# A change to a kernel

A Trainium2 kernel in raw Bass. Each change is traced through the code before it is run; then its result is given, and at the end why.

## The inputs

The reference program's inputs, by name, type and shape:

~~~text
L0_attn_hidden_states: float32 [2, 512, 256]
L0_attn_Wq: float32 [256, 256]
L0_attn_Wk: float32 [256, 64]
L0_attn_Wv: float32 [256, 64]
L0_attn_Wo: float32 [256, 256]
L0_ffn_w_gate_up: float32 [2048, 256]
L0_ffn_w_down: float32 [256, 1024]
L1_attn_W_in: float32 [768, 256]
L1_attn_b_in: float32 [768]
L1_attn_W_out: float32 [256, 256]
L1_attn_b_out: float32 [256]
L1_ffn_router_w: float32 [256, 8]
L1_ffn_gate_w: float32 [8, 256, 512]
L1_ffn_up_w: float32 [8, 256, 512]
L1_ffn_down_w: float32 [8, 512, 256]
~~~

## The kernel

This version passes the check below. Parts that the changes do not touch are left out, as marked.

~~~python
from contextlib import ExitStack
import numpy as np
import concourse.bass as bass
from concourse import mybir
ALU = mybir.AluOpType
ACT = mybir.ActivationFunctionType
F32 = mybir.dt.float32
BF16 = mybir.dt.bfloat16
F32R = mybir.dt.float32r
I32 = mybir.dt.int32
AX = mybir.AxisListType.X
P = 128
B, S, D = 2, 512, 256
TOK = B * S
NT = TOK // P
TB = S // P
KD = D // P
# ... lines 18 to 20 left out
INTER = 1024
NI = INTER // P
E, EI = 8, 512
KE = EI // P
EW = 2 * KD * EI + KE * D
MT = TOK // P + E - 1
SLOTS = MT * P
SPLIT = 3
WARM_UP = 18
ROWS_WARM, TILE_WARM = 4, 8
NSTACK = 6
KS = NSTACK * HD
KM = KS + SPLIT
RW = D + 4
TOKEN_COL, PROB_COL = D, D + 1
XR = TOK // P
# ... lines 37 to 42 stand in the diff
UNITS = B * KVH
STEPS = UNITS * TB
ROT = D // 2
def const_columns():
    widths = [("ident", P), ("before", P), ("ones", P), ("cos0", TB * 8), ("sin0e", TB * 4), ("sin0o", TB * 4),
              ("cos1", TB * ROT), ("sin1e", TB * ROT // 2), ("sin1o", TB * ROT // 2),
              ("desc", E), ("full", NT), ("lower", E * E), ("tile_id", MT), ("token", NT)]
    at, out = 0, {}
    for name, w in widths:
        out[name] = (at, w)
        at += w
    return out, at
def constants():
    cols, width = const_columns()
    c = np.zeros((P, width), np.float32)
    def put(name, a):
        lo, w = cols[name]
        c[:, lo:lo + w] = np.asarray(a, np.float32).reshape(-1, w) if np.asarray(a).size != w else np.ravel(a)
    def angles(dim):
        inv = (np.float32(1.0) / np.float32(10000.0) ** (np.arange(0, dim, 2, dtype=np.float32) / np.float32(dim)))
        pos = np.arange(S, dtype=np.float32)
        f = (pos[:, None] * inv[None, :]).astype(np.float32)
        return f.reshape(TB, P, dim // 2).transpose(1, 0, 2)
    p = np.arange(P)
    put("ident", np.eye(P))
    put("before", (p[:, None] < p[None, :]).astype(np.float32))
    put("ones", np.ones((P, P)))
    a = angles(HD // 2)
    put("cos0", np.repeat(np.cos(a), 2, axis=-1).reshape(P, -1))
    put("sin0e", -np.sin(a).reshape(P, -1))
    put("sin0o", np.sin(a).reshape(P, -1))
    a = angles(ROT)
    put("cos1", np.repeat(np.cos(a), 2, axis=-1).reshape(P, -1))
    put("sin1e", -np.sin(a).reshape(P, -1))
    put("sin1o", np.sin(a).reshape(P, -1))
    e = np.arange(E)
    put("desc", E - e)
# ... lines 80 to 86 stand in the diff
    r.view(np.int32)[:, TOKEN_COL] = TOK
    return r
SCORES_OF = ((0, 4), (4, 9), (9, 13), (13, 16))
STACK_ORDER = (8, 0, 1, 9, 2, 3, 4, 5, 6, 7)
SLACK, AHEAD = 2, 16
class Clock:
    PE = {"prob": .22, "score": .22, "values": .9, "stack_T": .45, "gate": .65, "up": .65, "down": .43, "heads_norm": .43, "max_rows": .22,
          "attn_T": .43, "wo": 1.7, "wo_half": 1.7, "rows_T": .43, "logits": 3.4}
    AFTER = .07
    ROWS_MOVED = 3.7
    def __init__(self):
        self.now = {"pe": 0., "act": 0., "dve": 0.}
        self.done = {}
    def needs(self, item):
        kind = item[0]
# ... lines 102 to 109 left out
        if kind in ("gate", "up", "down"):
            bank = {"gate": "bank6", "up": "bank7"}.get(kind, "bank" + str(6 + item[1] % 2))
# ... lines 112 to 116 left out
        if kind in ("stack_T", "attn_T", "wo", "rows_T", "logits"):
            return [("misc",)]
        return []
    def start(self, item):
        return max([self.now["pe"]] + [self.done.get(k, 0.) for k in self.needs(item)])
    def other(self, engine, time, what, since=0.):
        self.now[engine] = max(self.now[engine], since + self.AFTER) + time
        self.done[what] = self.now[engine] + self.AFTER
    def run(self, item):
        kind = item[0]
        if kind in self.PE:
# ... lines 128 to 147 left out
        elif kind in ("heads_norm", "wo"):
            self.other("dve", {"heads_norm": .8, "wo": 1.3}[kind], ("misc",), t)
        elif kind in ("stack_T", "attn_T", "rows_T", "logits"):
            self.other("act", {"stack_T": .9, "logits": .1}.get(kind, .48), ("misc",), t)
# ... lines 152 to 155 left out
        elif kind in ("slots", "norm_sums", "norm_root"):
            self.other("dve", {"slots": .55, "norm_sums": 1.2, "norm_root": .7}[kind], (kind,))
def attention_plan():
    fill = []
    for b in range(B):
# ... lines 161 to 165 left out
    total = sum(cost[f[0]] for f in fill)
    spent = 0
    after = {}
# ... lines 169 to 173 left out
    for n, (to, of) in enumerate(((3, 0), (4, 0), (5, 1))):
# ... lines 175 to 185 left out
    last = B - 1
# ... lines 187 to 222 left out
    def put(item, pace):
        while fill and (spent < pace - SLACK or spent < pace + AHEAD and clock.start(item) > clock.now["pe"] + 0.1
                        and clock.start(fill[0]) < clock.start(item) - 0.1):
            clock.run(fill[0])
            emit()
        clock.run(item)
        plan.append(item)
    for n in range(STEPS):
# ... lines 231 to 235 left out
        for hh in range(GR):
            pace = start + (total - start) * (GR * n + hh + 1) / (GR * STEPS)
# ... lines 238 to 246 left out
                items.append(("max_parts", u + 1))
            for item in items + after.pop((n, hh), []):
                put(item, pace)
    while fill:
        emit()
    plan += [("values", STEPS - 1)] + end
    assert not after
    return plan
def side_work(i):
    return {0: [("norm", 1)], 1: [("sum", 1)], 2: [("branch", 2)], 3: [("branch", 3)]}.get(i, [])
def two_gated_blocks(nc, x_in, wqkv_in, wo_in, wgu_in, wdn_in, win_in, bin_in, wout_in, bout_in,
                     router_in, experts_in, const_in, empty_in, out):
    cols, cwidth = const_columns()
# ... lines 260 to 266 stand in the diff
        def sem(name):
            return ctx.enter_context(nc.semaphore(name))
        def two_views(name, shape, parts):
            with nc.sbuf_tensor(name, shape, F32) as whole:
                pass
            assert sum(words for words, _ in parts) == int(np.prod(shape[1:]))
            return [whole] + [sb(f"{name}_{n}", [P, words], dt) for n, (words, dt) in enumerate(parts)]
        x = sb("x", [P, NT, D])
        xn, x_high0, w_high_rest = two_views("xn", [P, NT, RW], [(TB * RW, F32R), (TB * RW, F32R)])
        xnT, x_low_words = two_views("xnT", [P, KD, TOK], [(KD * TOK, F32R)])
        gx = sb("gx", [P, NT, D])
        Wm, _, x_high1, _ = two_views("experts", [P, E * EW], [(QK_AT, F32), (KD * S, F32R), (E * EW - QK_AT - KD * S, F32)])
        Sa, _, w_low_words, _ = two_views("shared", [P, 10240], [(WGU_AT, F32), (2 * KD * INTER, F32R), (10240 - WGU_AT - 2 * KD * INTER, F32)])
        late, w_high_words = two_views("late_weights", [P, 3 * INTER], [(3 * INTER, F32R)])
        wl0 = sb("wl0", [P, 1280])
        win = late[:, 0:6 * D].rearrange("p (k n) -> p k n", k=KD)
        wout = late[:, 6 * D:8 * D].rearrange("p (k n) -> p k n", k=KD)
        bin_b = late[:, 8 * D:11 * D]
        bout_b = late[:, 11 * D:12 * D]
# ... lines 286 to 291 left out
        xsT = sb("xsT", [P, 2, D])
# ... lines 293 to 296 left out
        smi = sb("smi", [P, NT], I32)
        tile_e = sb("tile_e", [P, MT], I32)
        tiles_n = sb("tiles_n", [P, 1], I32)
# ... lines 300 to 304 left out
        def slot_row(i, lo=0, hi=RW):
            a = i % XR
            if a < 3:
                return xs[:, a, lo:hi]
            return late[:, (a - 3) * RW + lo:(a - 3) * RW + hi]
# ... lines 310 to 324 left out
        qs = in_experts(8192).bitcast(BF16).rearrange("p (b h s) -> p b h s", b=B, h=HEADS)
        ks = in_experts(2048).bitcast(BF16).rearrange("p (b h s) -> p b h s", b=B, h=KVH)
        hT = in_experts(NI * S).rearrange("p (i s) -> p i s", i=NI)
        assert at[0] == QK_AT
        qk = in_experts(NT * QKH * HD).rearrange("p (j n) -> p j n", j=NT)
        vaug = in_experts(NT * KVH * VW).rearrange("p (j g c) -> p j g c", j=NT, g=KVH)
        an = in_experts(TB * D).rearrange("p (t n) -> p t n", t=TB)
        anT = in_experts(KD * S).rearrange("p (k s) -> p k s", k=KD)
        oTs = xs[:].rearrange("p a n -> p (a n)")[:, 0:S]
        mrow = in_experts(512).bitcast(BF16).rearrange("p (a s) -> p a s", a=2)
        late_expert = at[0] // EW
        stack_words = in_experts(TB * QKH * KS // 2)
        stack = stack_words.bitcast(BF16).rearrange("p (n c) -> p n c", c=KS)
        probs = Sa[:, 0:4096].rearrange("p (a h s) -> p a h s", a=2, h=GR)
        wgu = Sa[:, WGU_AT:WGU_AT + 2 * KD * INTER].rearrange("p (k n) -> p k n", k=KD)
        wdn = Sa[:, 8192:10240].rearrange("p (i n) -> p i n", i=NI)
        rot_a = gx[:, 0:5, :].rearrange("p a b -> p (a b)")
# ... lines 342 to 349 stand in the diff
        ytanh = bin_b[:, 2 * D:3 * D]
        squares = wl0[:, 1024:1280]
        hm = wl0[:, 0:1024].rearrange("p (a n) -> p a n", a=2)
        def w_high(k, lo, hi):
            if (k, lo // INTER) == (KD - 1, 1):
                return w_high_rest[:, lo - INTER:hi - INTER]
            return w_high_words[:, 2 * INTER * k + lo:2 * INTER * k + hi]
        def w_low(k, lo, hi):
            return w_low_words[:, 2 * INTER * k + lo:2 * INTER * k + hi]
        def x_high(b, k):
            return (x_high1 if b else x_high0)[:, S * k:S * k + S]
        def x_low(b, k):
            return x_low_words[:, TOK * k + S * b:TOK * k + S * b + S]
        weight_pieces = [(k, INTER * half) for half in range(2) for k in range(KD)]
        ps = ctx.enter_context(nc.psum_tensor("ps", [P, 8, 512], F32))
        misc = ps[:, 5, :]
        miscb = misc.bitcast(BF16)
        x_in_s = [sem(f"x_loaded{b}") for b in range(B)]
        names = ("acol_psum acol_ready act_step attn_T_ready bias_added branch_free branch_psum branch_ready "
                 "const_loaded cos1 counts down_ready down_tanh dve_step e_down e_gate e_gated e_h e_tanh e_up "
# ... lines 370 to 388 stand in the diff
            return u // KVH, u % KVH, r // TB, r % TB
        bank_use = {}
        uses = {2: 0, 3: 0, 6: 0, 7: 0}
        misc_use = {}
        end_bank = {("attn_T", B - 1, 1): 2, ("wo", B - 1, 0): 0, ("wo", B - 1, 1): 1, ("rows_T", B - 1, 0): 0, ("rows_T", B - 1, 1): 1,
                    ("logits", B - 1): 2}
        end_use = {it: n for n, it in enumerate(end_bank)}
        for it in plan:
            if it in end_bank:
                continue
            if it[0] in ("gate", "up") and it[2] == 0:
                b_ = (2 if it[1] == 2 else 6) + int(it[0] == "up")
            elif it[0] == "down" and it[2] == 0:
# ... lines 402 to 431 left out
        def tiles_from(eng, n_tiles, i, tile, drain):
            if i == MT:
                drain(i)
                return
            with eng.If(n_tiles > i):
                tile(i)
                tiles_from(eng, n_tiles, i + 1, tile, drain)
            with eng.Else():
                drain(i)
        def place_in_stack(a, h0=0, h1=QKH):
            return stack.rearrange("p (j h) c -> p j h c", j=TB)[:, :, h0:h1, HD * a:HD * a + HD]
        def prepare(b, stage, eng, ops, chain):
# ... lines 444 to 455 left out
            if stage == 0:
                eng.wait_ge(s["qk_copied"], 2 * (b + 1))
# ... lines 458 to 460 left out
                ops.tensor_tensor(ta, rot, angle("cos0", 8, [P, TB, QKH, 8]), ALU.mult)
                ops.tensor_tensor(tbp[:, :, :, :, 0], pair[:, :, :, :, 1], angle("sin0e", 4, shape4), ALU.mult)
                chain(ops.tensor_tensor(tbp[:, :, :, :, 1], pair[:, :, :, :, 0], angle("sin0o", 4, shape4), ALU.mult))
                chain(ops.tensor_tensor(rot, ta, tb, ALU.add))
# ... lines 465 to 479 left out
        def inverse_root(j0, j1, stage, ops, chain):
            v, y, t = st1[:, 0, j0:j1], st1[:, 4, j0:j1], st1[:, 1, j0:j1]
            if stage == 0:
                chain(ops.tensor_scalar(y.bitcast(I32), v.bitcast(I32), -0.5, float(0x5F3759DF), ALU.mult, ALU.add))
            else:
                chain(ops.tensor_tensor(t, y, y, ALU.mult))
                if ops is nc.gpsimd:
                    chain(ops.tensor_tensor(t, t, v, ALU.mult))
                    chain(ops.tensor_scalar(t, t, -0.5, 1.5, ALU.mult, ALU.add))
                    chain(ops.tensor_tensor(y, y, t, ALU.mult))
                else:
                    chain(ops.scalar_tensor_tensor(t, t, -0.5, v, ALU.mult, ALU.mult))
                    chain(ops.scalar_tensor_tensor(y, t, 1.5, y, ALU.add, ALU.mult))
# ... lines 493 to 498 left out
        def _(sp):
            sp.dma_start(x[:, 0:TB, :], x_in[:, 0:TB, :]).then_inc(x_in_s[0], 16)
            sp.dma_start(cst[:, 0:early_c], const_in[:, 0:early_c]).then_inc(s["const_loaded"], 16)
            sp.dma_start(wqkv, wqkv_in).then_inc(s["wqkv_loaded"], 16)
            sp.dma_start(x[:, TB:NT, :], x_in[:, TB:NT, :]).then_inc(x_in_s[1], 16)
            sp.dma_start(wgu, wgu_in).then_inc(s["wgu_loaded"], 16)
            sp.dma_start(wdn, wdn_in).then_inc(s["wdn_loaded"], 16)
            sp.dma_start(wo, wo_in).then_inc(s["wo_loaded"], 16)
            sp.dma_start(cst[:, early_c:cwidth], const_in[:, early_c:cwidth]).then_inc(s["late_loaded"], 16)
            sp.dma_start(router[:], router_in).then_inc(s["late_loaded"], 16)
            sp.dma_start(xs_dram.rearrange("(i p) d -> p i d", p=P),
                         empty_in.rearrange("p (o d) -> p o d", o=1).to_broadcast([P, MT, RW])).then_inc(s["slots_emptied"], 16)
            for u in range(UNITS):
                b, g = divmod(u, KVH)
                sp.wait_ge(s["misc_free"], misc_use[("max_rows", u)] + 1)
                for part in range(SPLIT):
                    sp.dma_start(qs[KS + part:KS + part + 1, b, GR * g:GR * g + GR, :],
                                 mrow[GR * part:GR * part + GR, u % 2, :]).then_inc(row_sem[u % 2], 16)
            sp.wait_ge(s["up_ready"], B * NI)
            for dst, src in ((win, win_in), (wout, wout_in), (bin_b, bin_in.partition_broadcast(P)), (bout_b, bout_in.partition_broadcast(P))):
                sp.dma_start(dst, src).then_inc(s["layer1_loaded"], 16)
            def expert_here(e):
                sp.wait_ge(exp_loaded[e], 16)
                sp.sem_inc(s["experts_here"], 1)
            def load_rows(i):
                sp.dma_start(slot_row(i), xs_dram[P * i:P * i + P, :]).then_inc(x_sem[i % XR], 16)
            sp.wait_ge(s["wo_ready"], B * TB // 2)
            for e in range(E):
                if e == late_expert:
                    sp.wait_ge(s["qT_psum"], KD)
                    sp.wait_ge(s["ksum_sq"], 1)
# ... lines 530 to 535 stand in the diff
                        load_rows(i)
                    for a in range(FIRST_EXPERTS):
# ... lines 538 to 547 stand in the diff
            sp.wait_ge(s["tile_experts"], 1)
# ... lines 549 to 561 stand in the diff
            pool.wait_ge(s["vone"], 1)
            nc.gpsimd.memset(vaug[:, :, :, HD:HD + 1], 1.0).then_inc(s["vone"], 1)
            pool.wait_ge(s["vone"], 2)
            nc.gpsimd.memset(ks[KS:P, :, :, :], 1.0).then_inc(s["vone"], 1)
            pool.wait_ge(s["vone"], 3)
            def lower_weights(piece):
                k, lo = weight_pieces[piece]
                pool.wait_ge(s["w_high_ready"], piece + 1)
                w = wgu[:, k, lo:lo + INTER]
                nc.gpsimd.tensor_tensor(w_low(k, lo, lo + INTER), w, w_high(k, lo, lo + INTER).bitcast(F32), ALU.subtract).then_inc(s["w_low_ready"], 1)
            def lower_rows(b):
                for k in range(KD):
                    pool.wait_ge(s["x_high_ready"], KD * b + k + 1)
                    pool.wait_ge(s["qkv_psum"], TB * (b + 1))
                    xk = xnT[:, k, S * b:S * b + S]
                    nc.gpsimd.tensor_tensor(x_low(b, k), xk, x_high(b, k).bitcast(F32), ALU.subtract).then_inc(s["x_low_ready"], 1)
# ... lines 578 to 590 left out
            def key_times_value(b):
                pool.wait_ge(s["rope_q"], b + 1)
                nc.gpsimd.tensor_tensor(kv[:, TB * b:TB * b + TB, :], qkv1[b][:, :, D:2 * D], qkv1[b][:, :, 2 * D:3 * D], ALU.mult
                                        ).then_inc(s["kv_ready"], 1)
            pool.wait_ge(s["qkv1_copied"], 1)
            pool.wait_ge(s["layer1_loaded"], 64)
            nc.gpsimd.tensor_tensor(qkv1[0][:, 1, :], qkv1[0][:, 1, :], bin_b, ALU.add).then_inc(s["bias_added"], 1)
            pool.wait_ge(s["bias_added"], 1)
            key_times_value(0)
            key_norms(0, pool, nc.gpsimd, chain)
            pool.sem_inc(s["norm_ready"], 1)
            pool.wait_ge(s["slots"], 1)
            pool.wait_ge(s["slots_emptied"], 16)
            pool.wait_ge(s["rows_norm"], 2 * NT)
            for j in range(NT):
                nc.gpsimd.indirect_dma_start(
# ... lines 607 to 630 stand in the diff
            def chain(ins):
                steps[0] += 1
                ins.then_inc(s["act_step"], 1)
                act.wait_ge(s["act_step"], steps[0])
            def apply_norm(b):
                act.wait_ge(s["std_ready"], B + b + 1)
                act.wait_ge(s["up_ready"], NI)
                for j in range(TB * b, TB * b + TB):
                    nc.scalar.activation(xn[:, j, 0:D], x[:, j, :], ACT.Identity, scale=st1[:, 4, j:j + 1], bias=st1[:, 5, j:j + 1]
                                         ).then_inc(s["rows_norm"], 1)
            for k in range(KD):
                act.wait_ge(s["xnT_psum"], k + 1)
                nc.scalar.activation(xnT[:, k, 0:S], ps[:, k, :], ACT.Copy).then_inc(s["xnT_ready"], 1)
            def projections(b):
                lo = 4 - 4 * b
                act.wait_ge(s["qkv_psum"], TB * (b + 1))
                for c in range(2):
                    nc.scalar.activation(qk[:, TB * b + 2 * c:TB * b + 2 * c + 2, :], ps[:, lo + 2 * c:lo + 2 * c + 2, 0:QKH * HD],
                                         ACT.Copy).then_inc(s["qk_copied"], 1)
# ... lines 650 to 655 left out
            def round_rows(b, k):
                act.wait_ge(s["xnT_ready"], KD * (b + 1))
                nc.scalar.activation(x_high(b, k), xnT[:, k, S * b:S * b + S], ACT.Copy).then_inc(s["x_high_ready"], 1)
# ... lines 659 to 665 left out
            act.wait_ge(s["xnT_psum"], B * KD)
# ... lines 667 to 671 left out
            def key_squares(b):
                for j in range(TB * b, TB * b + TB):
                    act.wait_ge(s["rope_q"], b + 1)
                    chain(nc.scalar.activation(squares, qkv1[b][:, j % TB, D:2 * D], ACT.Square, accum_out=st1[:, 2, j:j + 1]))
                nc.scalar.activation(st1[:, 3, TB * b:TB * b + TB], st1[:, 2, TB * b:TB * b + TB], ACT.Copy).then_inc(s["ksum_sq"], 1)
            for it in plan:
                kind = it[0]
                if kind == "qkv1" and it[1:] == (1, 2):
                    act.wait_ge(s["qkv1_psum"], 2)
                    act.wait_ge(s["stack_T"], 10 * B)
                    nc.scalar.activation(qkv1[0][:, 1, :], qkv1_bank(1).rearrange("p a n -> p (a n)")[:, 0:3 * D], ACT.Copy
                                         ).then_inc(s["qkv1_copied"], 1)
# ... lines 684 to 686 left out
                elif kind == "prob":
                    _, n, hh = it
                    act.wait_ge(s["prob_ready"], 4 * n + hh + 1)
# ... lines 690 to 701 left out
                elif kind == "norm_apply" and it[1] < B - 1:
# ... lines 703 to 720 left out
                elif kind == "down" and it[2] == NI - 1:
# ... lines 722 to 727 left out
                    nc.scalar.activation(gated[:, j % 2, 0:D], ps[:, 6 + j % 2, 0:D], ACT.Tanh, scale=0.25).then_inc(s["down_tanh"], 1)
# ... lines 729 to 741 left out
            def q_copy(n):
                b, k = divmod(n, KD)
                act.wait_ge(s["qT_psum"], n + 1)
                nc.scalar.activation(xnT[:, k, S * b:S * b + S], ps[:, q_bank[n], :], ACT.Copy).then_inc(s["qT_ready"], 1)
            def xsT_copy(i):
                act.wait_ge(s["xs_T"], i + 1)
                if i >= 2:
                    act.wait_ge(s["e_up"], i - 1)
                nc.scalar.activation(xsT[:, i % 2, :], ps[:, 4, 0:D], ACT.Copy).then_inc(s["xsT_ready"], 1)
# ... lines 751 to 755 left out
            def result_tanh(k):
                act.wait_ge(s["y_half"], k + 1)
                if k:
                    act.wait_ge(s["y_ready"], k)
                nc.scalar.activation(ytanh, ysb[:, k % 2, :], ACT.Tanh).then_inc(s["y_tanh"], 1)
            def tile(i):
# ... lines 762 to 767 left out
                if i + 1 < MT:
# ... lines 769 to 775 left out
            for n in range(B * KD):
# ... lines 777 to 779 left out
            for i in range(SURE):
                tile(i)
            n_tiles = act.value_load(tiles_n[0:1, 0:1], min_val=SURE, max_val=MT)
            tiles_from(act, n_tiles, SURE, tile, rest)
        @block.vector
        def _(dve):
# ... lines 786 to 797 left out
            def norm_root(b, stage):
# ... lines 799 to 802 left out
                if stage == 3:
                    nc.vector.scalar_tensor_tensor(st1[:, 5, j0:j1], mv[:, j0:j1, 0], -1.0, st1[:, 4, j0:j1], ALU.mult, ALU.mult
                                                   ).then_inc(s["std_ready"], 1)
            def apply_norm(layer, b):
                dve.wait_ge(s["std_ready"], B * layer + b + 1)
                for j in range(TB * b, TB * b + TB):
                    nc.vector.tensor_scalar(xn[:, j, 0:D], x[:, j, :], st1[:, 4, j:j + 1], st1[:, 5, j:j + 1], ALU.mult, ALU.add
                                            ).then_inc(s["rows_norm"], 1)
            for b in range(B):
# ... lines 812 to 818 left out
            for k in range(KD):
                dve.wait_ge(s["xnT_psum"], KD + k + 1)
                nc.vector.tensor_copy(xnT[:, k, S:2 * S], ps[:, KD + k, :]).then_inc(s["xnT_ready"], 1)
            def qkv1_bias(j):
                dve.wait_ge(s["qkv1_psum"], j + 1)
                if j == 0:
                    dve.wait_ge(s["stack_T"], 10 * B)
                nc.vector.tensor_tensor(qkv1[j // TB][:, j % TB, :], qkv1_bank(j).rearrange("p a n -> p (a n)")[:, 0:3 * D], bin_b, ALU.add
                                        ).then_inc(s["qkv1_ready"], 1)
            def rope1(b):
                r2 = qkv1[b][:, :, 0:2 * D].rearrange("p j (q n) -> p j q n", q=2)
# ... lines 830 to 839 left out
                dve.wait_ge(s["qkv1_ready"], biased(TB * b + TB - 1))
                dve.wait_ge(s["bias_added"], 1)
                nc.vector.tensor_tensor(ta, rot, angle("cos1", [P, TB, 2, ROT]), ALU.mult)
                nc.vector.tensor_tensor(tbp[:, :, :, :, 0], pair[:, :, :, :, 1], angle("sin1e", half), ALU.mult)
                chain(nc.vector.tensor_tensor(tbp[:, :, :, :, 1], pair[:, :, :, :, 0], angle("sin1o", half), ALU.mult))
                nc.vector.tensor_tensor(rot, ta, tb, ALU.add).then_inc(s["rope_q"], 1)
# ... lines 846 to 848 left out
            for it in plan:
# ... lines 850 to 864 left out
                elif kind == "slots":
                    to, of = it[1:]
                    dve.wait_ge(s["parts_in"], B)
                    nc.vector.tensor_copy(place_in_stack(to, 0, HEADS), place_in_stack(of, 0, HEADS)).then_inc(s["slots_copied"], 1)
                elif kind == "norm_sums":
                    _, b, c = it
                    dve.wait_ge(s["x1_part"], TB // 2 * b + c + 1)
# ... lines 872 to 874 left out
                elif kind == "norm_apply" and it[1] == B - 1:
# ... lines 876 to 887 left out
                elif kind == "gated":
# ... lines 889 to 894 left out
                    nc.vector.scalar_tensor_tensor(gated[:, c % 2, :], tanh_g[:, c % 2, :], 1.0, ps[:, bk, :], ALU.add, ALU.mult
                                                   ).then_inc(free_sem[bk], 1)
                elif kind == "hidden":
# ... lines 898 to 905 left out
                    nc.vector.tensor_tensor(hT[:, i, :], gated[:, c % 2, :], ps[:, bk, :], ALU.mult).then_inc(free_sem[bk], 1)
                    dve.wait_ge(free_sem[bk], n + 1)
                elif kind == "down" and it[2] == NI - 1:
                    j = it[1]
                    dve.wait_ge(s["down_tanh"], j + 1)
                    if j == 0:
                        dve.wait_ge(s["parts_done"], B)
                    bk, n = bank_use[("down", j)]
                    nc.vector.scalar_tensor_tensor(gx[:, j, :], gated[:, j % 2, 0:D], 1.0, ps[:, bk, 0:D], ALU.add, ALU.mult
# ... lines 915 to 921 left out
                elif kind == "heads_norm":
# ... lines 923 to 930 left out
                    nc.vector.tensor_tensor(an[:, :, 64 * g:64 * g + 64].rearrange("p t (h c) -> p t h c", h=GR),
                                            o4[:, :, :, 0:HD], r.to_broadcast([P, TB, GR, HD]), ALU.mult).then_inc(s["misc_free"], 1)
                elif kind == "wo":
# ... lines 934 to 940 left out
                    t = gx[:, j:j + 2, :].rearrange("p j n -> p (j n)")
                    xx = x[:, j:j + 2, :].rearrange("p j n -> p (j n)")
                    bank, read, value = place(it)
                    nc.vector.tensor_tensor(t, t, bank, ALU.mult).then_inc(read, 1)
                    dve.wait_ge(read, value)
                    nc.vector.scalar_tensor_tensor(xx, t, 0.25, xx, ALU.mult, ALU.add).then_inc(s["x1_part"], 1)
# ... lines 947 to 950 left out
                elif kind == "routing_start":
                    dve.wait_ge(s["late_loaded"], 32)
                    nc.vector.tensor_copy(xn[:, :, TOKEN_COL:TOKEN_COL + 1].bitcast(I32), const("token").rearrange("p (j o) -> p j o", o=1))
# ... lines 954 to 962 left out
            dve.wait_ge(*place(("logits", B - 1))[1:])
# ... lines 964 to 968 left out
            chain(nc.vector.tensor_tensor(l3, l3, desc, ALU.mult))
            chain(nc.vector.tensor_reduce(t83, l3, AX, ALU.max))
            chain(nc.vector.tensor_tensor(oh3, desc, t83.to_broadcast([P, NT, E]), ALU.is_equal))
            for level in range(2):
                chain(nc.vector.tensor_tensor(before_tile(level + 1), before_tile(level), before_tile(level, 1 << level), ALU.add))
            nc.vector.tensor_tensor(before_tile(3), before_tile(2), before_tile(2, 4), ALU.add).then_inc(s["onehot"], 1)
# ... lines 975 to 985 left out
            chain(nc.vector.tensor_reduce(tiles.rearrange("p (e o) -> p e o", o=1), big, AX, ALU.add))
            chain(nc.vector.tensor_tensor(big, const("lower").rearrange("p (e k) -> p e k", e=E),
                                          tiles.rearrange("p (o k) -> p o k", o=1).to_broadcast([P, E, E]), ALU.mult))
            chain(nc.vector.tensor_reduce(base.rearrange("p (e o) -> p e o", o=1), big, AX, ALU.add))
            nc.vector.tensor_tensor(end, base, tiles, ALU.add)
            chain(nc.vector.tensor_scalar_mul(base, base, float(P)))
            c3 = cnt[:, 0:64].rearrange("p (j e) -> p j e", j=NT)
            chain(nc.vector.tensor_tensor(l3, c3, base.rearrange("p (o e) -> p o e", o=1).to_broadcast([P, NT, E]), ALU.add))
            chain(nc.vector.tensor_tensor(l3, l3, oh3, ALU.mult))
            t8b = rsum[:, 0:NT]
            chain(nc.vector.tensor_reduce(t8b.rearrange("p (j o) -> p j o", o=1), l3, AX, ALU.add))
            nc.vector.tensor_copy(smi[:], t8b).then_inc(s["slots"], 1)
            te = tanh_g[:, 0, 0:MT * E].rearrange("p (i e) -> p i e", i=MT)
            tr = tanh_g[:, 0, 256:256 + MT]
            chain(nc.vector.tensor_tensor(te, const("tile_id").rearrange("p (i o) -> p i o", o=1).to_broadcast([P, MT, E]),
                                          end.rearrange("p (o e) -> p o e", o=1).to_broadcast([P, MT, E]), ALU.is_ge))
            chain(nc.vector.tensor_reduce(tr.rearrange("p (i o) -> p i o", o=1), te, AX, ALU.add))
            nc.vector.tensor_scalar_min(tile_e[:], tr, float(E - 1))
            nc.vector.tensor_copy(tiles_n[:], end[:, E - 1:E]).then_inc(s["tile_experts"], 1)
            def sum_tiles(b):
# ... lines 1006 to 1008 left out
                for j in range(j0 + 1, j0 + TB):
                    ins = nc.vector.scalar_tensor_tensor(kv[:, j0, :], kv[:, j, :], st1[:, 4, j:j + 1], kv[:, j0, :], ALU.mult, ALU.add)
# ... lines 1011 to 1013 left out
            def scaled_output(b):
# ... lines 1015 to 1017 left out
                for k in range(KD):
                    nc.vector.tensor_scalar_mul(wsc[:, b, k, :], wout[:, k, :], acol[:, KD * b + k:KD * b + k + 1]).then_inc(s["wsc_ready"], 1)
            def branch(c):
                two = lambda a: a[:, 2 * c:2 * c + 2, 0:D]
                bank = ps[:, branch_bank[c], :].rearrange("p (j n) -> p j n", j=2)
                dve.wait_ge(s["branch_psum"], c + 1)
                nc.vector.tensor_tensor(two(gx), bank, bout_b.rearrange("p (o n) -> p o n", o=1).to_broadcast([P, 2, D]), ALU.add
                                        ).then_inc(s["branch_free"], 1)
                dve.wait_ge(s["branch_free"], c + 1)
                nc.vector.tensor_tensor(two(gx), two(gx), two(xn), ALU.add).then_inc(s["branch_ready"], 1)
            qkv1_bias(TB + 1)
            qkv1_bias(TB + 2)
            dve.wait_ge(s["norm_ready"], 1)
            sum_tiles(0)
            qkv1_bias(TB + 3)
            scaled_output(0)
            rope1(1)
            branch(0)
# ... lines 1036 to 1046 stand in the diff
                    dve.wait_ge(s["hm_T"], i - 1)
                nc.vector.scalar_tensor_tensor(gated[:, i % 2, :], tanh_g[:, i % 2, :], 1.0, ps[:, i % 2, :], ALU.add, ALU.mult
                                               ).then_inc(s["e_gated"], 1)
# ... lines 1050 to 1057 stand in the diff
                    if kind == "norm":
                        key_norms(n, dve, nc.vector, chain)
                        sum_tiles(n)
                    elif kind == "sum":
                        scaled_output(n)
# ... lines 1063 to 1084 stand in the diff
                for _ in range(n):
                    nc.tensor.transpose(ps[:, bank, 0:P], ident, ident)
            pe.wait_ge(s["const_loaded"], 16)
            keep_warm(WARM_UP, 7)
            for b in range(B):
                for t in range(TB):
                    pe.wait_ge(s["rows_norm"], TB * b + t + 1)
                    for k in range(KD):
                        last = nc.tensor.transpose(ps[:, KD * b + k, P * t:P * t + P], xn[:, TB * b + t, P * k:P * k + P], ident)
                        if t == TB - 1:
                            last.then_inc(s["xnT_psum"], 1)
                if b == 0:
                    pe.wait_ge(s["wqkv_loaded"], 16)
                for k in range(KD):
                    pe.wait_ge(s["xnT_ready"], k + 1 if b == 0 else B * KD)
# ... lines 1100 to 1105 left out
            pe.wait_ge(s["qk_copied"], 2)
# ... lines 1107 to 1109 left out
            def misc_bank(it):
                if misc_use.get(it):
                    pe.wait_ge(s["misc_free"], misc_use[it])
            def wo_product(b, c, a, k, bank):
                at_ = P * (2 * c + a)
                return nc.tensor.matmul(bank[:, D * a:D * a + D], anT[:, k, at_:at_ + P], wo[:, k, :],
                                        start=k == 0 and a == 0, stop=k == KD - 1 and a == 1)
            def qkv(j, part):
# ... lines 1118 to 1127 left out
                elif j == 3:
                    pe.wait_ge(s["qkv1_copied"], 1)
                else:
                    pe.wait_ge(s["qkv1_ready"], biased(j - 2))
# ... lines 1132 to 1134 left out
                if part == 2:
                    last.then_inc(s["qkv1_psum"], 1)
            for it in plan:
                kind = it[0]
                if kind == "stack_T":
# ... lines 1140 to 1148 left out
                    elif n == 2:
                        pe.wait_ge(s["qk_copied"], 2 * B)
                        pe.wait_ge(s["v_copied"], B)
# ... lines 1152 to 1202 left out
                elif kind == "prob":
# ... lines 1204 to 1213 left out
                    nc.tensor.matmul(ps[:, 2 + hh % 2, :], ks[0:KM, b, g, P * t:P * t + P], qs[0:KM, b, GR * g + hh, :],
                                     start=True, stop=True).then_inc(s["prob_ready"], 1)
# ... lines 1216 to 1233 left out
                elif kind == "attn_T":
                    _, b, k = it
                    bank = place(it)[0]
                    g = (KVH // KD) * (k + 1) - 1 if b == B - 1 else KVH - 1
# ... lines 1238 to 1249 left out
                elif kind == "wo":
# ... lines 1251 to 1254 left out
                    for a in range(2):
                        for k in range(1 if b == B - 1 else 0, KD):
# ... lines 1257 to 1260 left out
                elif kind in ("gate", "up"):
# ... lines 1262 to 1271 left out
                    if i == 0:
                        pe.wait_ge(s["x_low_ready"], KD * b + k + 1)
# ... lines 1274 to 1280 left out
                elif kind == "down":
# ... lines 1282 to 1290 left out
                    ins = nc.tensor.matmul(ps[:, bk, 0:D], hT[:, i, P * (j % TB):P * (j % TB) + P], wdn[:, i, :],
# ... lines 1292 to 1300 left out
            nc.tensor.matmul(ps[:, 5, 0:NT * E + E], const("before"), onehot, start=True, stop=False)
            nc.tensor.matmul(ps[:, 5, 0:NT * E + E], const("ones"), before_tile(3), start=False, stop=True).then_inc(s["counts"], 1)
            whole_qkv(TB + 2)
            def rows_T(i):
                pe.wait_ge(x_sem[i % XR], 16 * (i // XR + 1))
                if i:
                    pe.wait_ge(s["xsT_ready"], i)
                for k in range(KD):
                    last = nc.tensor.transpose(ps[:, 4, P * k:P * k + P], slot_row(i, P * k, P * k + P), ident)
                last.then_inc(s["xs_T"], 1)
# ... lines 1311 to 1317 left out
            def down(i):
                pe.wait_ge(s["hmT_ready"], i + 1)
                if i:
                    pe.wait_ge(s["y_half"], i)
                else:
                    pe.wait_ge(s["branch_free"], 2)
                for k in range(KE):
                    last = nc.tensor.matmul(ps[:, 6, 0:D], hmT[:, i % 2, P * k:P * k + P],
                                            Wm[:, bass.ds(base[i] + 2 * KD * EI + D * k, D)], start=k == 0, stop=k == KE - 1)
                last.then_inc(s["e_down"], 1)
            base = {}
            def tile(i):
# ... lines 1330 to 1332 left out
                pe.wait_ge(s["xsT_ready"], i + 1)
                if i >= 2:
                    pe.wait_ge(s["e_gated"], i - 1)
                for k in range(KD):
                    last = nc.tensor.matmul(ps[:, i % 2, :], xsT[:, i % 2, P * k:P * k + P], Wm[:, bass.ds(base[i] + EI * k, EI)],
# ... lines 1338 to 1343 left out
                for k in range(KD):
                    last = nc.tensor.matmul(ps[:, 2 + i % 2, :], xsT[:, i % 2, P * k:P * k + P], Wm[:, bass.ds(base[i] + EI * (KD + k), EI)],
                                            start=k == 0, stop=k == KD - 1)
                last.then_inc(s["e_up"], 1)
                if i + 1 < MT:
# ... lines 1349 to 1351 left out
            def q_T(n):
                b, k = divmod(n, KD)
                pe.wait_ge(s["rope_q"], b + 1)
                if n == B * KD - 1:
# ... lines 1356 to 1358 left out
                last.then_inc(s["qT_psum"], 1)
# ... lines 1360 to 1367 left out
            def branch(c):
                pe.wait_ge(s["wsc_ready"], KD * (2 * c // TB + 1))
                pe.wait_ge(s["qT_ready"], KD * (2 * c // TB + 1))
                if c >= 2:
                    pe.wait_ge(s["branch_free"], c)
                for a in range(2):
                    j = 2 * c + a
                    for k in range(KD):
                        last = nc.tensor.matmul(ps[:, branch_bank[c], D * a:D * a + D], xnT[:, k, P * j:P * j + P], wsc[:, j // TB, k, :],
# ... lines 1377 to 1382 left out
            pe.wait_ge(s["qkv1_ready"], biased(NT - 2))
# ... lines 1384 to 1387 left out
            pe.wait_ge(s["qkv1_ready"], biased(NT - 1))
            pe.wait_ge(s["qT_ready"], B * KD)
# ... lines 1390 to 1394 left out
            for i in range(SURE):
# ... lines 1396 to 1401 left out
            n_tiles = pe.value_load(tiles_n[0:1, 0:1], min_val=SURE, max_val=MT)
# ... lines 1403 to 1405 left out
            tiles_from(pe, n_tiles, SURE, tile, rest)
def kernel(**inputs):
    import concourse.bacc as bacc
    from concourse.bass_utils import run_bass_kernel_spmd
    def deep(w):
        w = np.asarray(w)
        return np.ascontiguousarray(w.reshape(w.shape[0] // P, P, w.shape[1]).transpose(1, 0, 2))
    a = {k: np.asarray(v) for k, v in inputs.items()}
    g, u, d = a["L1_ffn_gate_w"], a["L1_ffn_up_w"], a["L1_ffn_down_w"]
    experts = np.stack([np.concatenate([deep(w[e]).reshape(P, -1) for w in (g, u, d)], axis=1) for e in range(E)])
    arrays = {
        "x": deep(a["L0_attn_hidden_states"].reshape(TOK, D)),
        "wqkv": deep(np.concatenate([a["L0_attn_Wq"], a["L0_attn_Wk"], a["L0_attn_Wv"]], axis=1)),
# ... lines 1419 to 1431 left out
    args = [nc.dram_tensor(f"in_{n}", v.shape, mybir.dt.from_np(v.dtype), kind="ExternalInput").ap() for n, v in arrays.items()]
    out = nc.dram_tensor("out_x", (P, NT, D), F32, kind="ExternalOutput").ap()
# ... lines 1434 to 1436 left out
    return np.ascontiguousarray(y.transpose(1, 0, 2)).reshape(B, S, D)
~~~

## The check

Each version is built for the chip and then run in the instruction-level simulator with its race detector on. The run must end, and the outputs must be finite and agree with the reference within bounds. A version can fail by a data race, a semaphore race, a deadlock, NaN or inf, wrong values, a read of memory that it has not written, or a refusal by the build. The simulator fills memory that was never written with NaN and refuses most reads of bytes that still belong to an earlier tile.

## Change 1, to the kernel above

~~~diff
--- before.py
+++ after.py
@@ -37,6 +37,8 @@
 FIRST_EXPERTS = 3
 SURE = TOK // P
 VW = 32
+HELD = SURE - 1
+GATHERED = 4
 QK_AT = 8192 + 2048 + NI * S
 WGU_AT = 4096
 LN_EPS = 1e-5
@@ -80,7 +82,7 @@
     put("full", np.arange(NT) * P)
     put("lower", (e[None, :] < e[:, None]).astype(np.float32).ravel())
     put("tile_id", np.arange(MT))
-    put("token", p[:, None] + P * np.arange(NT)[None, :])
+    put("token", p[:, None] * NT + np.arange(NT)[None, :])
     return c
 def empty_row():
     r = np.zeros((P, RW), np.float32)
@@ -260,7 +262,9 @@
     plan = attention_plan()
     early_c = cols["cos1"][0]
     xs_dram = nc.dram_tensor("slot_rows", (SLOTS, RW), F32, kind="Internal").ap()
-    y_dram = nc.dram_tensor("expert_results", (TOK, D), F32, kind="Internal").ap()
+    xg_dram = nc.dram_tensor("token_rows", (TOK, 2 * D), F32, kind="Internal").ap()
+    xg_rows = xg_dram.rearrange("(p j) d -> p j d", p=P)
+    out_rows = out.rearrange("p j d -> (p j) d")
     with ExitStack() as ctx:
         def sb(name, shape, dt=F32):
             return ctx.enter_context(nc.sbuf_tensor(name, shape, dt))
@@ -342,8 +346,8 @@
         qkv1 = (stack_words[:, 0:TB * 3 * D].rearrange("p (j n) -> p j n", j=TB), Sa[:, 0:TB * 3 * D].rearrange("p (j n) -> p j n", j=TB))
         kv = Sa[:, 6144:8192].rearrange("p (j n) -> p j n", j=NT)
         rope_t = Sa[:, 4096:6144]
-        yg = Sa[:, 0:2048].rearrange("p (j n) -> p j n", j=NT)
-        ya = Sa[:, 4096:6144].rearrange("p (j n) -> p j n", j=NT)
+        held = Sa[:, 0:D * HELD].rearrange("p (j n) -> p j n", j=HELD)
+        gathered = x[:].rearrange("p (a c) n -> p a (c n)", a=GATHERED)
         hmT = Sa[:, 8192:9216].rearrange("p (a n) -> p a n", a=2)
         wsc = Sa[:, 3072:4096].rearrange("p (b k n) -> p b k n", b=B, k=KD)
         ysb = bin_b[:, 0:2 * D].rearrange("p (a n) -> p a n", a=2)
@@ -370,19 +374,18 @@
                  "early_gate_free early_up_free end_free exp_done experts_here first_part gate_free gate_ready heads_T "
                  "heads_copied hmT_ready hm_T identb_ready ksum_sq kv_ready kv_summed late_loaded layer1_loaded logits "
                  "max_done misc_free mparts_ready mrow_psum norm_ready onehot out_ready parts_done parts_in pool_step "
-                 "prob_ready product_done product_ready qT_psum qT_ready qk_copied qkv1_copied qkv1_psum qkv1_ready "
+                 "prob_ready product_ready qT_psum qT_ready qk_copied qkv1_copied qkv1_psum qkv1_ready "
                  "qkv_psum results_stored rope_q rows_T rows_norm scattered score_ready slots slots_copied "
                  "slots_emptied stack_T stack_copied stack_copied2 std_ready tanh_done tile_experts up_free up_ready "
                  "v_copied values_done vone w_high_ready w_low_ready wdn_loaded wgu_loaded wo_loaded wo_ready "
-                 "wqkv_loaded wsc_ready x1_part x_high_ready x_low_ready xnT_psum xnT_ready xsT_ready xs_T y_half "
+                 "wqkv_loaded wsc_ready x1_part x_stored g_stored x_high_ready x_low_ready xnT_psum xnT_ready xsT_ready xs_T y_half "
                  "y_ready y_tanh").split()
         s = {n: sem(n) for n in names}
         row_sem = [sem(f"max_rows_moved{a}") for a in range(2)]
-        y_store = [sem(f"y_stored{a}") for a in range(2)]
+        out_store = [sem(f"out_stored{a}") for a in range(GATHERED)]
+        gather_sem = [sem(f"token_rows_here{a}") for a in range(GATHERED)]
         exp_loaded = [sem(f"expert{e}_in") for e in range(E)]
         x_sem = [sem(f"slot_rows_loaded{a}") for a in range(XR)]
-        result_sem = [sem(f"results_loaded{q}") for q in range(NT // 2)]
-        out_sem = [sem(f"out_stored{q}") for q in range(NT // 2)]
         block = ctx.enter_context(nc.Block())
         def score_at(m):
             u, r = divmod(m, 16)
@@ -530,6 +533,8 @@
                     sp.wait_ge(s["kv_ready"], 1)
                 sp.dma_start(Wm[:, e * EW:(e + 1) * EW], experts_in[e]).then_inc(exp_loaded[e], 16)
                 if e == FIRST_EXPERTS - 1:
+                    sp.wait_ge(s["x1_part"], B * TB // 2)
+                    sp.dma_start(xg_rows[:, :, 0:D], x[:]).then_inc(s["x_stored"], 16)
                     sp.wait_ge(s["scattered"], 16 * NT)
                     sp.wait_ge(s["qkv1_psum"], NT)
                     for i in range(XR):
@@ -538,10 +543,12 @@
                         expert_here(a)
             for e in range(FIRST_EXPERTS, E):
                 expert_here(e)
+            sp.wait_ge(s["branch_ready"], NT // 2)
+            sp.dma_start(xg_rows[:, :, D:2 * D], gx[:]).then_inc(s["g_stored"], 16)
             def reload_rows(i):
                 if i + XR < MT:
                     sp.wait_ge(s["xs_T"], i + 1)
-                    sp.wait_ge(y_store[i % 2], 16 * (i // 2 + 1))
+                    sp.wait_ge(out_store[i % GATHERED], 16 * (i // GATHERED + 1))
                     load_rows(i + XR)
             for i in range(SURE):
                 reload_rows(i)
@@ -549,13 +556,6 @@
             n_tiles = sp.value_load(tiles_n[0:1, 0:1], min_val=SURE, max_val=MT)
             tiles_from(sp, n_tiles, SURE, reload_rows, lambda i: None)
             sp.wait_ge(s["results_stored"], 1)
-            for q in range(NT // 2):
-                sp.dma_start(yg[:, 2 * q:2 * q + 2, :], y_dram.rearrange("(j p) d -> p j d", p=P)[:, 2 * q:2 * q + 2, :]).then_inc(result_sem[q], 16)
-            for q in range(NT // 2):
-                sp.wait_ge(s["out_ready"], q + 1)
-                sp.dma_start(out[:, 2 * q:2 * q + 2, :], x[:, 2 * q:2 * q + 2, :]).then_inc(out_sem[q], 16)
-            for q in range(NT // 2):
-                sp.wait_ge(out_sem[q], 16)
         @block.gpsimd
         def _(pool):
             nc.gpsimd.memset(vaug[:, :, :, HD:VW], 0.0).then_inc(s["vone"], 1)
@@ -607,24 +607,37 @@
                     out=xs_dram[:, :], out_offset=bass.IndirectOffsetOnAxis(ap=smi[:, j:j + 1], axis=0),
                     in_=xn[:, j, :], in_offset=None).then_inc(s["scattered"], 16)
             key_times_value(1)
+            def by_token(i):
+                return bass.IndirectOffsetOnAxis(ap=slot_row(i, TOKEN_COL, TOKEN_COL + 1).bitcast(I32), axis=0)
+            def gather(i):
+                if i >= GATHERED:
+                    pool.wait_ge(out_store[i % GATHERED], 16 * (i // GATHERED))
+                pool.wait_ge(x_sem[i % XR], 16 * (i // XR + 1))
+                nc.gpsimd.indirect_dma_start(
+                    out=gathered[:, i % GATHERED, :], out_offset=None, in_=xg_dram[:, :], in_offset=by_token(i),
+                    bounds_check=TOK - 1, oob_is_err=False).then_inc(gather_sem[i % GATHERED], 16)
             def store(i):
-                pool.wait_ge(s["y_ready"], i + 1)
+                pool.wait_ge(s["out_ready"], i + 1)
                 nc.gpsimd.indirect_dma_start(
-                    out=y_dram[:, :], out_offset=bass.IndirectOffsetOnAxis(ap=slot_row(i, TOKEN_COL, TOKEN_COL + 1).bitcast(I32), axis=0),
-                    in_=ysb[:, i % 2, :], in_offset=None, bounds_check=TOK - 1, oob_is_err=False).then_inc(y_store[i % 2], 16)
+                    out=out_rows[:, :], out_offset=by_token(i),
+                    in_=gathered[:, i % GATHERED, 0:D], in_offset=None, bounds_check=TOK - 1, oob_is_err=False
+                ).then_inc(out_store[i % GATHERED], 16)
+                if i + GATHERED - 1 < MT:
+                    gather(i + GATHERED - 1)
             def all_stored(n):
-                for a in range(2):
-                    pool.wait_ge(y_store[a], 16 * ((n + 1 - a) // 2))
+                for i in range(n, min(n + GATHERED - 1, MT)):
+                    pool.wait_ge(gather_sem[i % GATHERED], 16 * (i // GATHERED + 1))
+                for a in range(GATHERED):
+                    pool.wait_ge(out_store[a], 16 * ((n + GATHERED - 1 - a) // GATHERED))
                 pool.sem_inc(s["results_stored"], 1)
+            pool.wait_ge(s["x_stored"], 16)
+            pool.wait_ge(s["g_stored"], 16)
+            for i in range(GATHERED - 1):
+                gather(i)
             for i in range(SURE):
                 store(i)
             n_tiles = pool.value_load(tiles_n[0:1, 0:1], min_val=SURE, max_val=MT)
             tiles_from(pool, n_tiles, SURE, store, all_stored)
-            for q in range(NT // 2 - 1, NT // 2):
-                pool.wait_ge(result_sem[q], 16)
-                pool.wait_ge(s["branch_ready"], NT // 2)
-                nc.gpsimd.tensor_tensor(ya[:, 2 * q:2 * q + 2, :], yg[:, 2 * q:2 * q + 2, :], gx[:, 2 * q:2 * q + 2, :], ALU.mult
-                                        ).then_inc(s["product_ready"], 1)
         @block.scalar
         def _(act):
             steps = [0]
@@ -1036,11 +1049,28 @@
             branch(1)
             def result(k):
                 dve.wait_ge(s["e_down"], k + 1)
-                if k >= 2:
-                    dve.wait_ge(y_store[k % 2], 16 * (k // 2))
                 nc.vector.tensor_scalar_mul(ysb[:, k % 2, :], ps[:, 6, 0:D], slot_row(k, PROB_COL, PROB_COL + 1)).then_inc(s["y_half"], 1)
+                if k < HELD:
+                    dve.wait_ge(s["y_tanh"], k + 1)
+                    nc.vector.scalar_tensor_tensor(held[:, k, :], ytanh, 1.0, ysb[:, k % 2, :], ALU.add, ALU.mult).then_inc(s["y_ready"], 1)
+                    return
+                row = gathered[:, k % GATHERED, :]
+                dve.wait_ge(s["y_half"], k + 1)
+                dve.wait_ge(gather_sem[k % GATHERED], 16 * (k // GATHERED + 1))
+                nc.vector.tensor_tensor(row[:, D:2 * D], ysb[:, k % 2, :], row[:, D:2 * D], ALU.mult).then_inc(s["product_ready"], 1)
+                dve.wait_ge(s["product_ready"], k + 1)
                 dve.wait_ge(s["y_tanh"], k + 1)
-                nc.vector.scalar_tensor_tensor(ysb[:, k % 2, :], ytanh, 1.0, ysb[:, k % 2, :], ALU.add, ALU.mult).then_inc(s["y_ready"], 1)
+                nc.vector.scalar_tensor_tensor(row[:, D:2 * D], ytanh, 1.0, row[:, D:2 * D], ALU.add, ALU.mult).then_inc(s["y_ready"], 1)
+                dve.wait_ge(s["y_ready"], k + 1)
+                nc.vector.tensor_tensor(row[:, 0:D], row[:, D:2 * D], row[:, 0:D], ALU.add).then_inc(s["out_ready"], 1)
+            def final(k):
+                row = gathered[:, k % GATHERED, :]
+                dve.wait_ge(s["y_ready"], k + 1)
+                dve.wait_ge(gather_sem[k % GATHERED], 16 * (k // GATHERED + 1))
+                nc.vector.tensor_tensor(row[:, D:2 * D], held[:, k, :], row[:, D:2 * D], ALU.mult).then_inc(s["product_ready"], 1)
+                dve.wait_ge(s["product_ready"], k + 1)
+                nc.vector.tensor_tensor(row[:, 0:D], row[:, D:2 * D], row[:, 0:D], ALU.add).then_inc(s["out_ready"], 1)
+            finals = {SURE - 3: (0, 1), SURE - 2: (2, 3), SURE - 1: (4, 5), SURE: (6,)}
             def tile(i):
                 dve.wait_ge(s["e_tanh"], i + 1)
                 if i >= 2:
@@ -1050,8 +1080,16 @@
                 dve.wait_ge(s["e_gated"], i + 1)
                 dve.wait_ge(s["e_up"], i + 1)
                 nc.vector.tensor_tensor(hm[:, i % 2, :], gated[:, i % 2, :], ps[:, 2 + i % 2, :], ALU.mult).then_inc(s["e_h"], 1)
+                last_rows(i)
+            def last_rows(i):
+                if i >= SURE:
+                    for k in finals.get(i, ()):
+                        final(k)
                 if i:
                     result(i - 1)
+                if i < SURE:
+                    for k in finals.get(i, ()):
+                        final(k)
             for i in range(SURE):
                 tile(i)
                 for kind, n in side_work(i):
@@ -1063,22 +1101,7 @@
                     elif kind == "branch":
                         branch(n)
             n_tiles = dve.value_load(tiles_n[0:1, 0:1], min_val=SURE, max_val=MT)
-            tiles_from(dve, n_tiles, SURE, tile, lambda i: result(i - 1))
-            def total(q):
-                if q == NT // 2 - 1:
-                    dve.wait_ge(s["product_ready"], 1)
-                else:
-                    dve.wait_ge(s["product_done"], q + 1)
-                nc.vector.tensor_tensor(x[:, 2 * q:2 * q + 2, :], ya[:, 2 * q:2 * q + 2, :], x[:, 2 * q:2 * q + 2, :], ALU.add
-                                        ).then_inc(s["out_ready"], 1)
-            for q in range(NT // 2):
-                if q < NT // 2 - 1:
-                    dve.wait_ge(result_sem[q], 16)
-                    nc.vector.tensor_tensor(ya[:, 2 * q:2 * q + 2, :], yg[:, 2 * q:2 * q + 2, :], gx[:, 2 * q:2 * q + 2, :], ALU.mult
-                                            ).then_inc(s["product_done"], 1)
-                if q:
-                    total(q - 1)
-            total(NT // 2 - 1)
+            tiles_from(dve, n_tiles, SURE, tile, last_rows)
         @block.tensor
         def _(pe):
             def keep_warm(n, bank):
~~~

### Trace

1. The diff, hunk by hunk.
   - Constants: HELD = 7, GATHERED = 4 (SURE = 8, NT = 8, XR = 8, MT = 15).
   - "token" becomes p*8 + j.
   - `y_dram` goes. `xg_dram` (1024, 512) and the views `xg_rows` and `out_rows` arrive.
   - `yg` and `ya` go. `held` = Sa[:, 0:1792]; `gathered` = x viewed as [P, 4, 512].
   - Semaphores: 11 removed (`product_done`, 2 `y_store`, 4 `result_sem`, 4 `out_sem`), 10 added (`x_stored`, `g_stored`, 4 `out_store`, 4 `gather_sem`).
   - SP: stores x and gx into `xg_dram`; reload waits on `out_store`; the final load and store loops go.
   - Pool: adds `gather`; `store` writes `out`; the product tail goes.
   - Vector: `result` has two paths; `final`, `finals` and `last_rows` are new; `total` goes.

2. Token numbering. `deep` puts token j*128+p at x[p, j], and the host's `y.transpose(1, 0, 2)` inverts the same layout. A row of `xg_rows` "(p j) d" is p*8+j, as is a row of `out_rows`, and "token" names p*8+j. Row p=5, j=3 is 43 in all three. The largest is 127*8+7 = 1023, within `bounds_check=TOK - 1`; the empty row carries 1024 and is skipped. Of the printed lines, only the gather and the store use the token value as a row address.

3. Does x still have readers or writers when `gather(0)` overwrites x[:, 0:2, :]?
   - Writers: the `wo` update increments `x1_part` four times, and SP waits `B * TB // 2` = 4 before the x store.
   - Store: Pool waits `x_stored` at 16, the full count, which the Trainium skill says is the only value that means all data has landed.
   - The layer-1 normalisation on ScalarE and VectorE reads x; Pool passed `rows_norm` at `2 * NT` = 16 before scattering, and the statistics precede those. The old `total` reads are removed.
   - The way is clear for the overwrite.

4. Is gx complete when stored? Each `branch(c)` writes gx pair c and increments `branch_ready` on its last write; SP waits 4. Branches 0 and 1 precede the tiles; 2 and 3 follow tiles 2 and 3. Pool waits `g_stored` 16 before any gather, so both halves of each DRAM row are written before they are read.

5. Can the new SP wait on `branch_ready` starve the tiles? Before it SP has issued rows 0 to 7 and all the experts and passed every `expert_here`. Branch 3 needs only tiles 0 to 3 and printed semaphores that SP does not raise later. VectorE first waits on a gather in `final(0)` at i = 5, after branch 3. No cycle here.

6. `held` overlaps qkv1[1] (Sa 0:3072): rows 0 and 1, and the q part of row 2. The first write is `result(0)` in tile(1). Who may still read?
   - PE's q_T: PE waits `qT_ready` at B*KD before its tile loop, and `e_down` 1 comes later.
   - Pool's `key_times_value(1)`: VectorE runs `sum_tiles(1)` in `side_work(0)`, before tile(1), and consumes kv that Pool writes. The waits of `sum_tiles` are left out; the old kv reads needed that same ordering.
   - ScalarE's `key_squares(1)` feeds the norms of the same side work; those waits are left out too.
   - wsc starts at 3072, kv at 6144, hmT at 8192, all outside `held`. Nothing printed contradicts the order.

7. First trips of VectorE. i = 1 to 4: `result(0..3)` fill held 0 to 3, `y_ready` 1 to 4. i = 5: `result(4)`, then `final(0)`, `final(1)`. `final(0)` waits `y_ready` 1 and gather_sem[0] 16, multiplies, waits `product_ready` 1, adds, `out_ready` 1. Each dependent pair has a wait between its halves, which the Trainium skill requires even on one VectorE queue.

8. Pool against VectorE, by number.
   - Prologue: gathers 0, 1, 2.
   - store(0) issues gather(3), needed by `final(3)` at i = 6.
   - store(1) issues gather(4) after out_store[0] ≥ 16; store(2) issues gather(5). `final(4)` and `final(5)` run at i = 7, while out_ready 3 comes at i = 6.
   - store(3) issues gather(6); `final(6)` runs at i = 8, before `result(7)`.
   - store(4) issues gather(7), after `final(4)` at i = 7; `result(7)` waits gather_sem[3] ≥ 32.
   - No gather waits on a store whose row VectorE finishes later than the row it wants.

9. Counters at the switch. After `final(6)`: product 7, out_ready 7, y_ready 7. `result(7)` raises product to 8 and waits 8, y_ready to 8 and waits 8, then out_ready 8. Last, n = 15: `drain(15)` runs `result(14)`, each count 15. With n = 8, `drain(8)` does `final(6)` then `result(7)`. Every tile is finished exactly once.

10. The removed `y_store` wait guarded ysb[k % 2]. Is that slot still read when `result(k)` writes it? Pool no longer reads ysb. ScalarE's tanh of k-2 is behind the `y_tanh` wait in `result(k-2)`; VectorE's own older read in `result(k-2)` is covered by `y_ready` k-1, which `result_tanh(k-1)` waits for before it raises the `y_tanh` k that `result(k-1)` waits for. ytanh is protected by `result_tanh`'s wait on `y_ready` k, raised by the instruction that reads it. In the held path, `y_tanh` k+1 implies `y_half` k+1.

11. Shared DMA semaphores. Two DMAs in flight on one semaphore can satisfy a wait early. gather(i+4) waits for store(i) in full, and store(i+4) follows VectorE's use of gather(i+4); store(i) follows VectorE's wait on gather(i). So each `gather_sem[a]` and `out_store[a]` has one DMA in flight.

12. Slot rows. `reload_rows(i)` waits `xs_T` i+1 and store(i). That store follows gather(i) and the PROB read in `result(i)`, so no reader of the old row remains. Does PE hang on rows_T(8) in tile(7)? It needs reload(0), hence store(0), hence `final(0)` in VectorE's trip 5, which needs nothing of PE's tile 7. Row 14 needs store(6), whose `final(6)` comes in trip 8, while PE wants that row no earlier than tile 13.

13. The drain. Row loads reach 14 whatever n is, so gathers n to n+2 have rows. `all_stored` waits those gathers, clipped at MT, then (n+3-a)//4 stores per slot: n = 8 gives 2 each; n = 15 gives 4, 4, 4, 3. SP ends on `results_stored`, so no output write is left open.

14. Skipped rows and legality. An index of 1024 leaves old x or old row bytes, finite and already written. The printed part of `empty_row` starts from zeros and only the token is visible as set; such rows are never stored to `out`. Stores of different tiles name disjoint tokens. The gather's shape is [P, 512] from 512-word rows, index int32 [P, 1], issued by GpSimd, as the Trainium skill asks for indirect DMA. No SBUF is added.

15. Forecast. No step ended in a fault. The riskiest access is `held` over qkv1[1], closed by `side_work(0)` placing `sum_tiles` before `result(0)` and by PE's `qT_ready` wait. Next is `gather(0)` over x, closed by Pool's `rows_norm`, `x_stored` and `g_stored` waits. The unseen waits in `sum_tiles` leave some doubt; a pass is expected.

Verdict before the run: it passes the check (chance of passing: 86 in 100).

### Result

The version failed with a semaphore race.

~~~text
SemaphoreRace: The program ends on core 0 but no engine of the core is ordered after these semaphore increments. Wait for each on core 0 before the program ends (a plain Pool drain also waits for Pool's own DMAs):
  semaphore $224 slot_rows_loaded6: SP (I-161) (incremented it to 32)
~~~

## Trying a fix

The message says that no engine is ordered after the increment to 32 of `slot_rows_loaded6`, that is `x_sem[6]`, which SP's load of row 14 makes. `reload_rows(6)` always issues that load, since SURE is 8. Pool gathers only rows 0 to n+2, and PE's printed waits follow the tiles it runs, so with n below 12 row 14 has no waiter. Only slot 6 is named, so n is likely 11. The old tail had SP issue later DMAs on its own queue and wait `out_sem`, which likely ordered the end after the loads. Change 1 removed that tail and left `sp.wait_ge(s["results_stored"], 1)` last. A repair must leave some engine ordered after every row load that is issued, on every path. SP's end serves every n, and the loop covers rows 11 to 13 too.

~~~diff
--- before.py
+++ after.py
@@ -557,4 +557,6 @@
             tiles_from(sp, n_tiles, SURE, reload_rows, lambda i: None)
             sp.wait_ge(s["results_stored"], 1)
+            for a in range(XR):
+                sp.wait_ge(x_sem[a], 16 * ((MT + XR - 1 - a) // XR))
         @block.gpsimd
         def _(pool):
~~~

With MT 15 and XR 8 the new waits ask 32 of slots 0 to 6 and 16 of slot 7, exactly the loads issued for any n of at least 8, so none can hang. They stand at SP's end, where no tile, gather or store needs SP again, and touch no memory. The remaining risk is an output mismatch, since the report at the program's end may have preceded the comparison of values. Chance of passing: 93 in 100.

The patched version passed the check.

The run confirms that the reported increment now has a waiter. It leaves n = 11 likely rather than shown, and the patched version was not run on a chip. The patch cures the fault: the program now ends after every row load. It keeps the whole change and gives up no printed overlap, because the waits follow `results_stored`. Pool's `all_stored` could wait for the unread rows instead, before its `sem_inc`.

## Why change 1 failed

The message gives the rule: some engine must be ordered after every DMA's increment before the program ends, even for a row that nobody reads. Before the change, SP issued full-width DMAs behind the load and waited for them. By the Trainium skill, a semaphore write lands after earlier writes from that SDMA engine. The unread row harms no output; what an increment landing after the end would do on a chip is left open.

The trace in hindsight. Step 13 went wrong. It recorded "Row loads reach 14 whatever n is" and used this only to show that gathers have rows; it then closed on "no output write is left open". It assumed that only output writes need a waiter at the end, and did not pair each load with a wait.

The step itself had the gathers end at n+2, which leaves rows beyond that without a printed wait whenever they exist. The SP drain was `lambda i: None`.

Step 1 noted that "the final load and store loops go", but no later step listed the waits that went with them, `sp.wait_ge(out_sem[q], 16)` among these. In the failing version SP's last wait, `results_stored`, follows Pool's gathers and stores, not the loads of rows that Pool never gathers. The patched version waits for those at the same place.

To carry over. When a change removes a tail of DMAs and waits from a queue, match every DMA still issued with a wait that some engine executes for each possible trip count, either on that DMA's own semaphore or on something ordered after its increments. This includes prefetched rows that nobody reads.
